# A change to a kernel

A Trainium2 kernel in raw Bass. Each change is traced through the code before it is run; then its result is given, and at the end why.

## The inputs

The reference program's inputs, by name, type and shape:

~~~text
L0_attn_x: float32 [4, 1024, 512]
L0_attn_Wq: float32 [512, 512]
L0_attn_Wk: float32 [512, 512]
L0_attn_Wv: float32 [512, 512]
L0_attn_Wo: float32 [512, 512]
L0_attn_rms_w: float32 [512]
L0_ffn_W_syn: float32 [2048, 512]
L0_ffn_b_syn: float32 [2048]
L0_ffn_W_out: float32 [512, 2048]
L0_ffn_b_out: float32 [512]
L0_ffn_gamma: float32 [512]
L0_ffn_beta: float32 [512]
~~~

## The kernel

This version passes the check below. Parts that the changes do not touch are left out, as marked.

~~~python
from contextlib import ExitStack
import concourse.bass as bass
from concourse import mybir
F32 = mybir.dt.float32
F16 = mybir.dt.float16
BF16 = mybir.dt.bfloat16
I32 = mybir.dt.int32
ALU = mybir.AluOpType
ACT = mybir.ActivationFunctionType
AX = mybir.AxisListType
P = 128
E = 512
H, DH = 16, 32
# ... lines 14 to 16 left out
NB = N // P
# ... lines 18 to 34 left out
def build(nc, x, Wq, Wk, Wv, Wo, rms_w, W_syn, b_syn, W_out, b_out, gamma, beta,
          t_rot, t_dmask, t_qdec, t_kdec, t_rc, t_keep, t_ident, t_iota, out):
    ctx = ExitStack()
    with ctx:
# ... lines 39 to 74 left out
        dump_x, dump_y = (area2[:, 4608 + 256 * n:4864 + 256 * n].bitcast(BF16) for n in range(2))
        qk = area2[:, 0:2048].rearrange("p (r n) -> p r n", r=2)
        v = sb("v", [P, 2, E], F32)
        Pr = sb("Pr", [P, 2, 4, P], F32)
        unused = Pr.rearrange("p r j c -> p (r j c)").bitcast(F16)
        pair_c = sb("pair_c", [P, 2 * E], F32)
        rt = pair_c[:, 0:E]
        vd = pair_c[:, E:2 * E]
        hl = sb("hl", [P, 2, N], F16)
        xrn = sb("xrn", [P, RING, 2, E], F32)
        xr, xn = xrn[:, :, 0, :], xrn[:, :, 1, :]
        xhl = sb("xhl", [P, 2, E], F16)
        xT = sb("xT", [P, 2, 2 * KB, P], F16)
        pair_a = sb("pair_a", [P, 2 * E], F32)
        aT = pair_a[:, 0:E].rearrange("p (g c) -> p g c", g=HG)
        sq = pair_a[:, E:2 * E].rearrange("p (g c) -> p g c", g=HG)
        weighed = [Pr[:, 0], Pr[:, 1], aT, sq]
        state = sb("state", [P, P], F32)
        kvs = sb("kvs", [P, P], F32)
        pair_b = sb("pair_b", [P, 2 * E], F32)
        y, o = pair_b[:, 0:E], pair_b[:, E:2 * E]
        cand = sb("cand", [P, 2, SEGS * 8], F32)
        top = sb("top", [P, RANKS], F32)
        sel = sb("sel", [P, RANKS], F32)
        st6 = sb("st6", [P, 2, 6], F32)
        seed6 = sb("seed6", [P, 4, 6], F32)
        c = sb("c", [P, 64], F32)
        names = {}
        def col(name, n=1):
            k = names.setdefault(name, sum(m for m in widths.values()))
            widths.setdefault(name, n)
            return c[:, k:k + n]
        widths = {}
        mv, ve, r256, nm = col("mv", 2), col("ve"), col("r256"), col("nm")
        mvD, veD, rD = col("mvD", 2), col("veD"), col("rD")
        mrD = col("mrD")
        veR, rstdR = col("veR"), col("rstdR")
        evenR, backR, unitsR = (col(k) for k in ("evenR", "backR", "unitsR"))
        mhalf, half = col("mhalf"), col("half")
        xsum, xmean, xvar, eps_x = (col(k) for k in ("xsum", "xmean", "xvar", "eps_x"))
        ysum, ymean, yvar, eps_y = (col(k) for k in ("ysum", "ymean", "yvar", "eps_y"))
        none_left, crowded = col("none_left"), col("crowded")
        nt0, nt1, pre, nt2, t2 = (col(k) for k in ("nt0", "nt1", "pre", "nt2", "t2"))
        s1, s2, s3, rank, val, m8, fail, thr = (col(k) for k in ("s1", "s2", "s3", "rank", "val", "m8", "fail", "thr"))
        ndh, noff, vq = col("ndh"), col("noff"), col("vq")
        gs, so, ppp = col("gs"), col("so"), col("ppp")
        scale_syn, scale_out = col("scale_syn"), col("scale_out")
        fb8 = col("fb8", 8)
        tops = col("tops", 5)
        wo_back, wo_units, out_units = col("wo_back"), col("wo_units"), col("out_units")
        failed = fail.bitcast(BF16)[:, 0:1]
        failint = sb("failint", [P, 1], I32)
        pc = sb("pc", [P, 64], F32)
        rmsw = sb("rmsw", [P, KB], F32)
        syn_thr, out_thr = (pc[:, 21:22], pc[:, 22:23]), (pc[:, 46:47], pc[:, 47:48])
        bs16 = cand[:, 1, 0:N // P]
        halfrows = [m.bitcast(F16) for m in (pair_a, pair_b, pair_c)]
        signs_a, signs_b, _ = halfrows
        woutT32 = woutT.rearrange("p b n -> p (b n)").bitcast(F32)
        syn_in = [woutT32[:, 0:N], woutT32[:, N:2 * N], area1[:, 0:N], area1[:, N:2 * N]]
        out_in = [hl.rearrange("p a n -> p (a n)").bitcast(F32), area1[:, 3 * N:4 * N], syn_in[0], syn_in[1]]
        qkv_in = area2.rearrange("p (m b d) -> p m b d", m=3, b=KB)
        slot3, slot4 = (xrn[:, n].rearrange("p a n -> p (a n)").bitcast(F16) for n in (3, 4))
        syn_t = [hl[:, 0, :], hl[:, 1, :], slot3, unused]
        syn_other = [signs_a, signs_b, signs_a, slot4]
        out_t = [slot4, slot4, slot4, slot3]
        halves_3 = [ahl.rearrange("p a g c -> p (a g c)"), xhl.rearrange("p a n -> p (a n)")]
        proj = [pb("proj0"), pb("proj1")]
        rows4 = ctx.enter_context(nc.psum_tensor("rows4", [P, HG * 512], F32))[:]
        sbank = [rows4[:, i * 512:(i + 1) * 512] for i in range(HG)]
        p_av = sbank[3]
        p_ffn, p_wo = pb("p_ffn"), pb("p_wo")
        heads_out = rows4.rearrange("p (i n) -> p i n", i=HG)[:, :, 0:P]
        dmask4 = dmask.rearrange("p (b i) c -> p i b c", i=HG)
        flips = {1: [sbank[1], sbank[2], p_av, p_ffn], 3: [sbank[1], sbank[2], p_av, p_ffn]}
        x_flips = [[sbank[1], sbank[2]], [p_av, sbank[0]]]
        half_ffn = [p_ffn[:, 0:E // 2], p_av[:, 0:E // 2]]
        h_flips = [proj[0], proj[1], sbank[1], sbank[2]]
        rowsums = {"syn": p_wo[:, 8:12], "out": p_wo[:, 16:20]}
        S = {k: sem(k) for k in (
            *(f"{w}_loaded{q}" for w in ("syn", "out") for q in range(4)), *(f"qkv_loaded{m}" for m in range(3)),
            "synT0", "synT2", "syn_flip", "syn_flat1", "syn_flat3", "x_flip", *(f"outT{q}" for q in range(4)),
            "ident_loaded", "ident16_ready", "rot_loaded", "b_loaded", "bb_loaded", "rows_loaded", "tables_loaded", "dmask_loaded", "wo_loaded", "constants",
            "qkv_abs", "row_ready", "row_top", "row_all", "qkv_scale", "qkv_whi0", "qkv_whi1", "qkv_whi2", "qkv_wlo",
            "bsyn_max", "bout_ready", "syn_abs", "syn_absv", "syn_sum", "syn_thr", "syn_sign", "syn_tern",
            "out_abs", "out_sum", "out_mean", "out_thr", "out_sign", *(f"out_tern{q}" for q in range(4)), "gb_scale", "gb_ready", "wo_scaled", "wo_abs", "wo_factor", "wo_high", "wo_low", "spread", "spread_root",
            "x_loaded0", "x_loaded1", "ln_stat", "r256_ready", "nm_ready", "xn_ready", "xh_ready", "xl_ready", "xT_ready",
            "qkv_done", "z_done", "qkv_out", "z_out", "rot_step", "vd_ready", "beta_added", "xnb_ready",
            "qT_joined", "qTd_ready", "qk_hi", "qk_lo", "qST", "kST", "scores_done", "P_ready", "inter_done", "av_done",
            "aT_ready", "units_ready", "wo_seeded", "ffn_seeded", "diag_ready", "factors_spread", "an_ready", "ah_ready", "al_ready", "sq_ready", "kv_done", "ss_done", "veR_ready", "rstdR_ready", "even_ready", "rest_step", "row_units", "wo_done", "att_added",
            "sq_sum", "kvs_ready", "state_ready",
            "guess_step", "guess_ready", "sum1", "sum2", "sum3", "nt_step", "w_out", "seg_done", "top_step",
            "hq_ready", "hq_flip", "hq_high", "hq_low", "half_stat", "t_ready", "fail_ready", "fail_all", "fail_count", "general", "thr_ready", "h_ready", "hi_ready", "lo_ready", "hiT", "loT",
            "ffn_done", "y_ready", "yst", "rD_ready", "yn_ready", "yg_ready", "out_ready", "out_stored", "seed", "passed")}
        block = ctx.enter_context(nc.Block())
        class Tile:
            def __init__(self, i, k):
                self.n = i * 2 + k
                self.par = k % 2
                self.half = i + k // 2
        def wait(eng, name, tile, per, n):
            value = tile.n * per + n
            if value <= 0:
                return
            eng.wait_ge(S[name], value)
        def carried(n):
            return n - (n + CHUNKS - 1) // CHUNKS
        def kept(n):
            return n - n // CHUNKS
        def scaled(n):
            return carried(n) - n // CHUNKS
        def wait_for(eng, name, value):
            if value > 0:
                eng.wait_ge(S[name], value)
        def has_state(t):
            return t.n % CHUNKS > 0
        def leaves_state(t):
            return t.n % CHUNKS < CHUNKS - 1
        def apart(eng):
            eng.sem_inc(S["passed"], 1)
        def slot(ring, t):
            return ring[:, t.n % RING, :]
        def run_steps(eng, step):
            for s in range(NT - 1):
                step(eng, s // 2, s % 2)
        def net(d):
            return slot(xn, d) if d.n >= NT - 3 else y
        def final(d):
            return slot(xn, d) if d.n >= NT - 3 else o
        def turn(b, n):
            return (0, 1, 3, 2)[n] if b.n == 0 else n
        T28, T29, T30, T31 = Tile(NT // 2 - 2, 0), Tile(NT // 2 - 2, 1), Tile(NT // 2 - 1, 0), Tile(NT // 2 - 1, 1)
        def stage(i, p, k):
            t = Tile(i, p + k)
            return t if 0 <= t.n < NT else None
        @block.sync
        def _(sp):
            def rows(vector, n):
                return vector.rearrange("(a n) -> a n", a=1).broadcast_to([P, n])
            def load(dst, src, name):
                sp.dma_start(dst, src).then_inc(S[name], 16)
            def load_x(n):
                load(xr[:, n % RING, :], x[n * P:(n + 1) * P, :], f"x_loaded{n % 2}")
            def load_out(q):
# ... lines 219 to 223 left out
            def load_wo():
                for k in range(4):
                    for chunks, first in ((slice(k, 4), 32 * k), (slice(0, k), P * (4 - k))):
                        n = chunks.stop - chunks.start
                        if n:
                            rows32 = slice(32 * k, 32 * k + 32)
                            load(wo_in[rows32, chunks, :], bass.AP(Wo.tensor, first * E, [[E, 32], [160 * E, n], [1, E]]), "wo_loaded")
                            weights = bass.AP(rms_w.tensor, first % P * KB + first // P, [[KB, 32], [32 * KB + 1, n]])
                            sp.dma_start(rmsw[rows32, chunks], weights,
# ... lines 233 to 329 left out
        def _(act):
# ... lines 331 to 409 left out
            def state_scaled(t):
                wait_for(act, "state_ready", kept(t.n))
# ... lines 412 to 414 left out
                for g in range(HG):
                    head = slice(g * DH, (g + 1) * DH)
                    nc.scalar.activation(kvs[:, head], state[:, head], ACT.Copy,
                                         scale=rc[:, t.n % CHUNKS, g:g + 1]).then_inc(S["kvs_ready"], 1)
            def search_begun(t):
                wait(act, "guess_ready", t, 1, 1)
                nc.scalar.activation(pre, nt0, ACT.Identity, bias=noff).then_inc(S["nt_step"], 1)
# ... lines 422 to 503 left out
            def first_count(t):
                wait(act, "guess_ready", t, 1, 1)
                wait(act, "z_out", t, 4, 4)
                wait(act, "av_done", t, 1, 0)
                nc.scalar.activation(unused, z[:, t.par, :], ACT.Sign, bias=nt0, accum_out=s1).then_inc(S["sum1"], 1)
# ... lines 509 to 528 left out
            def attention_out(t):
# ... lines 530 to 533 left out
                nc.scalar.activation(sq, heads_out, ACT.Square).then_inc(S["sq_ready"], 1)
# ... lines 535 to 578 left out
            def step(act, i, p):
# ... lines 580 to 602 left out
                if has_state(t) and leaves_state(t):
# ... lines 604 to 650 left out
        def _(pool):
# ... lines 652 to 655 left out
            nc.gpsimd.memset(state, 0.0).then_inc(S["constants"], 1)
# ... lines 657 to 665 left out
            def biases(a):
                wait(pool, "xl_ready", a, 1, 1)
                nc.gpsimd.tensor_tensor(slot(xn, a), slot(xn, a), boutx, ALU.add).then_inc(S["xnb_ready"], 1)
                if a.n == 0:
                    nc.gpsimd.tensor_tensor(slot(xr, a), slot(xr, a), bet, ALU.add).then_inc(S["beta_added"], 1)
# ... lines 671 to 682 left out
            def rotary_added(b):
# ... lines 684 to 686 left out
                nc.gpsimd.tensor_tensor(q4[:, :, :, 0:8], q4[:, :, :, 0:8], r4, ALU.add).then_inc(S["rot_step"], 1)
# ... lines 688 to 694 left out
            def q_joined(t):
                wait(pool, "qST", t, 16, 16)
                wait_for(pool, "inter_done", carried(t.n))
                nc.gpsimd.tensor_tensor(qTd, qkT[:, 0, 0], qkT[:, 0, 1], ALU.add).then_inc(S["qT_joined"], 1)
            def v_decayed(t):
# ... lines 700 to 703 left out
                nc.gpsimd.tensor_tensor(vd.rearrange("p (h e) -> p h e", h=H),
                                        v[:, t.par, :].rearrange("p (h e) -> p h e", h=H),
                                        kdec.unsqueeze(2).to_broadcast([P, H, DH]), ALU.mult).then_inc(S["vd_ready"], 1)
# ... lines 707 to 727 left out
            def root_of_squares(u):
                wait(pool, "veR_ready", u, 1, 1)
                nc.gpsimd.tensor_tensor(rstdR, veR, mhalf, ALU.pow).then_inc(S["rstdR_ready"], 1)
# ... lines 731 to 744 left out
            def squares_added(t):
                wait(pool, "sq_ready", t, 1, 1)
                nc.gpsimd.tensor_tensor(sq[:, 0:2, :], sq[:, 0:2, :], sq[:, 2:4, :], ALU.add).then_inc(S["sq_sum"], 1)
                wait(pool, "sq_sum", t, 2, 1)
                nc.gpsimd.tensor_tensor(sq[:, 0, :], sq[:, 0, :], sq[:, 1, :], ALU.add).then_inc(S["sq_sum"], 1)
# ... lines 750 to 752 left out
            def out_added(d):
# ... lines 754 to 757 left out
                nc.gpsimd.tensor_tensor(final(d), net(d), slot(xr, d), ALU.add).then_inc(S["out_ready"], 1)
            def out_threshold():
                pool.wait_ge(S["out_mean"], 1)
                nc.gpsimd.tensor_scalar(out_thr[0], scale_out, 1e-8, 0.5, ALU.add, ALU.mult).then_inc(S["out_thr"], 1)
                pool.wait_ge(S["out_thr"], 1)
                nc.gpsimd.tensor_scalar(out_thr[1], out_thr[0], -1.0, 1.0, ALU.mult, ALU.mult).then_inc(S["out_thr"], 1)
            def step(pool, i, p):
# ... lines 765 to 769 left out
                if leaves_state(t):
# ... lines 771 to 834 left out
        def _(pe):
# ... lines 836 to 858 left out
            def syn_flipped(q):
                for g in range(4):
                    if q == 3:
                        pe.wait_ge(S["syn_flat1"], g + 1)
                    for k in range(KB):
                        at = slice(g * E + k * P, g * E + (k + 1) * P)
                        for n, signs in enumerate((syn_other[q], syn_t[q])):
                            pe.wait_ge(S["syn_sign"], q - 1 + n + 1)
                            last = nc.tensor.matmul(flips[q][g][:, k * P:(k + 1) * P], signs[:, at], ident16,
                                                    start=n == 0, stop=n == 1)
                    last.then_inc(S["syn_flip"], 1)
            def x_flipped(a):
                for l, name in enumerate(("xh_ready", "xl_ready")):
                    wait(pe, name, a, 1, 1)
                    for k in range(KB):
                        last = nc.tensor.matmul(x_flips[a.n][l][:, k * P:(k + 1) * P], xhl[:, l, k * P:(k + 1) * P],
                                                ident16, start=True, stop=True)
                    last.then_inc(S["x_flip"], 1)
            def projection(b, n, between=None):
# ... lines 878 to 902 left out
                for m, (k, w) in enumerate(pairs):
# ... lines 904 to 907 left out
                    last = nc.tensor.matmul(bank, xT[:, b.par, k, :], w, start=m == 0, stop=m == len(pairs) - 1)
                last.then_inc(S["qkv_done" if n < 3 else "z_done"], 1)
            def prologue():
                first, second = Tile(0, 0), Tile(0, 1)
                pe.wait_ge(S["ident_loaded"], 16)
                pe.wait_ge(S["constants"], 7)
                pe.wait_ge(S["ident16_ready"], 1)
                x_flipped(first)
                row_flipped(0)
                row_spread(0)
                row_flipped(1)
                row_spread(1)
                def third_row():
                    row_flipped(2)
                    row_spread(2)
                projection(first, 0, third_row)
                x_flipped(second)
                projection(first, 1)
                row_flipped(3)
                projection(first, 2)
                projection(second, 0)
                sums_spread("syn")
                projection(second, 1)
                pe.wait_ge(S["syn_thr"], 1)
                row_spread(3)
                syn_flipped(1)
                projection(second, 2)
                projection(first, 3)
                syn_flipped(3)
                projection(first, 4)
                projection(first, 6)
                row_flipped(4)
                projection(first, 5)
                row_spread(4)
            def rows32(n):
                return slice(32 * n, 32 * n + 32)
            def head_out(b, i):
                return sbank[i][rows32((i - b) % 4), 0:P]
            def scores(t):
                wait(pe, "qST", t, 16, 16)
                wait(pe, "kST", t, 16, 16)
                wait(pe, "sq_ready", t, 1, 0)
                wait_for(pe, "state_ready", kept(t.n))
                wait(pe, "veR_ready", t, 1, 0)
                wait(pe, "fail_count", t, 1, 0)
                wait(pe, "an_ready", t, 1, 0)
                for b in range(HG):
                    for l, m in ((0, 0), (0, 1), (1, 0)):
                        for i in range(HG):
                            last = nc.tensor.matmul(sbank[i][:, b * P:(b + 1) * P], qkT[rows32(i), 1, l, b, :],
                                                    qkT[rows32(i), 0, m, b, :], start=l + m == 0, stop=l == 1)
                last.then_inc(S["scores_done"], 1)
            def values(t):
                wait(pe, "P_ready", t, 4, 4)
                for b in range(HG):
                    for i in range(HG):
                        h = 4 * b + i
                        last = nc.tensor.matmul(head_out(b, i), v[:, t.par, h * DH:(h + 1) * DH], weighed[i][:, b, :],
                                                start=not has_state(t), stop=True, skip_group_check=True)
                last.then_inc(S["av_done"], 1)
            def earlier_values(t):
                wait_for(pe, "qTd_ready", carried(t.n + 1))
                wait_for(pe, "state_ready", kept(t.n))
                wait(pe, "P_ready", t, 4, 4)
                for b in range(HG):
                    for i in range(HG):
                        last = nc.tensor.matmul(head_out(b, i), state[rows32(i), b * DH:(b + 1) * DH], qTd[rows32(i), b, :],
                                                start=True, stop=False, skip_group_check=True)
                last.then_inc(S["inter_done"], 1)
            def state_added(t):
                wait_for(pe, "vd_ready", kept(t.n + 1))
                wait(pe, "sq_ready", t, 1, 1)
                for h in range(H):
                    b, i = h // 4, h % 4
                    last = nc.tensor.matmul(sbank[2][rows32(i), b * DH:(b + 1) * DH],
                                            qk[:, t.par, E + h * DH:E + (h + 1) * DH],
                                            vd[:, h * DH:(h + 1) * DH], start=True, stop=True)
                last.then_inc(S["kv_done"], 1)
            def failures(u):
                wait(pe, "fail_ready", u, 1, 1)
                wait(pe, "sq_ready", u, 1, 1)
                nc.tensor.matmul(sbank[1][:, 0:1], ones16, failed, start=True, stop=True).then_inc(S["fail_all"], 1)
            def factors_spread(u):
                wait(pe, "diag_ready", u, 1, 1)
                nc.tensor.matmul(sbank[2][:, P:2 * P], ones16, diag, start=True, stop=True).then_inc(S["factors_spread"], 1)
            def network_high(d, between=None, at=10):
                wait(pe, "hiT", d, 16, 16)
                wait(pe, "ffn_seeded", d, 1, 0)
                for k in range(NB):
                    if k == at and between:
                        between()
                    nc.tensor.matmul(p_ffn, hT[:, k, :], woutT[:, k, :], start=False, stop=False, skip_group_check=True)
            def first_network(u):
                d = Tile(0, 0)
                wait(pe, "hiT", d, 16, 16)
                for q in (0, 2, 3):
                    pe.wait_ge(S[f"outT{q}"], 16)
                for k in range(2 * NB):
                    if k == 6:
                        squares_summed(u)
                    if k == 7:
                        failures(u)
                    if k == NB:
                        wait(pe, "loT", d, 16, 16)
                    for cols in (slice(0, P), slice(2 * P, E)):
                        nc.tensor.matmul(p_ffn[:, cols], hT[:, k, :], woutT[:, k % NB, cols],
                                         start=k == 0 and cols.start == 0, stop=False, skip_group_check=True)
                pe.wait_ge(S["outT1"], 16)
                for k in range(2 * NB):
                    last = nc.tensor.matmul(p_ffn[:, P:2 * P], hT[:, k, :], woutT[:, k % NB, P:2 * P],
                                            start=False, stop=k == 2 * NB - 1, skip_group_check=True)
                last.then_inc(S["ffn_done"], 1)
            def network_low(d, between=None):
                wait(pe, "loT", d, 16, 16)
                for k in range(NB):
                    if k == 4 and between:
                        between()
                    last = nc.tensor.matmul(p_ffn, hT[:, NB + k, :], woutT[:, k, :], start=False, stop=k == NB - 1,
                                            skip_group_check=True)
                last.then_inc(S["ffn_done"], 1)
            def attention_projected(u, between=None):
                wait(pe, "ah_ready", u, 1, 1)
                if u.n == 0:
                    pe.wait_ge(S["wo_low"], 1)
                    pe.wait_ge(S["out_mean"], 1)
                wait(pe, "wo_seeded", u, 1, 0)
                terms = [(l, w, g) for l, w in ((0, 0), (0, 1), (1, 0)) for g in range(HG)]
                for m, (l, w, g) in enumerate(terms):
                    if l and g == 0 and between:
                        between()
                    if l and g == 0:
                        wait(pe, "al_ready", u, 1, 1)
                    last = nc.tensor.matmul(p_wo, ahl[:, l, g, :], wo[:, w, g, :], start=m == 0 and u.n == 0,
                                            stop=m == len(terms) - 1, skip_group_check=True)
                last.then_inc(S["wo_done"], 1)
            def squares_summed(t):
                wait(pe, "sq_sum", t, 2, 2)
                nc.tensor.matmul(sbank[0][:, 0:1], sq[:, 0, :], ones[:, 0:1], start=True, stop=True).then_inc(S["ss_done"], 1)
            def step(pe, i, p):
                b, t, u, d = (stage(i, p, k) for k in (1, 0, -1, -2))
                if u and u.n == 0:
                    failures(u)
                if d and d.n == 0:
                    first_network(u)
                elif d:
                    network_high(d, lambda: failures(u))
                    network_low(d)
                if b.n > 1:
                    if t.n > 2:
                        factors_spread(u)
                    for n in range(3):
                        projection(b, n)
                        if n == 0 and t.n <= 2:
                            factors_spread(u)
                scores(t)
                projection(b, 3)
                if t.n == 0:
                    sums_spread("out")
                if u:
                    attention_projected(u)
                projection(b, 4)
                if has_state(t):
                    earlier_values(t)
                values(t)
                projection(b, 5)
                if leaves_state(t):
                    state_added(t)
                projection(b, 6)
                if t.n != 1:
                    squares_summed(t)
            def last_failures():
                wait(pe, "fail_ready", T31, 1, 1)
                wait(pe, "veR_ready", T31, 1, 1)
                nc.tensor.matmul(sbank[0][:, 1:2], ones16, failed, start=True, stop=True).then_inc(S["fail_all"], 1)
            def last_sums():
                wait(pe, "sq_ready", T31, 1, 1)
                factors_spread(T31)
            def last_flipped(q):
                pe.wait_ge(S["hq_ready"], q + 1)
                wait(pe, "z_out", T31, 4, 4)
                wait(pe, "P_ready", T31, 4, 4)
                for k in range(4):
                    last = nc.tensor.transpose(h_flips[q][:, k * P:(k + 1) * P],
                                               z[:, 1, (4 * q + k) * P:(4 * q + k + 1) * P], ident)
                last.then_inc(S["hq_flip"], 1)
            def last_network(q, name):
                pe.wait_ge(S[name], q + 1)
                wait(pe, "y_ready", T31, 1, 0)
                at = NB if name == "hq_low" else 0
                for k in range(4 * q, 4 * q + 4):
                    for l in range(2):
                        network_half(at, k, l)
            def network_half(at, k, l):
                return nc.tensor.matmul(half_ffn[l], hT[:, at + k, :], woutT[:, k, l * E // 2:(l + 1) * E // 2],
                                        start=at + k == 0, stop=at + k == 2 * NB - 1)
            def last_halves():
                pe.wait_ge(S["hq_low"], 4)
                for l in range(2):
                    for at in (0, NB):
                        for k in range(NB - 4, NB):
                            last = network_half(at, k, l)
                    last.then_inc(S["ffn_done"], 1)
            def last_steps():
                network_high(T29, lambda: failures(T30))
                network_low(T29)
                factors_spread(T30)
                scores(T31)
                attention_projected(T30)
                earlier_values(T31)
                values(T31)
                network_high(T30, lambda: squares_summed(T31), 11)
                last_failures()
                network_low(T30, last_sums)
                attention_projected(T31, lambda: last_flipped(0))
                last_flipped(1)
                last_network(0, "hq_high")
                last_network(0, "hq_low")
                last_network(1, "hq_high")
                last_flipped(2)
                last_network(1, "hq_low")
                last_flipped(3)
                last_network(2, "hq_high")
                last_network(2, "hq_low")
                last_halves()
            prologue()
            run_steps(pe, step)
            last_steps()
        @block.vector
        def _(dve):
            done = [0]
            def then(ins):
                done[0] += 1
                ins.then_inc(S["seed"], 1)
                dve.wait_ge(S["seed"], done[0])
            def pow2(dst, src):
                then(nc.vector.tensor_scalar(dst.bitcast(I32), src.bitcast(I32), 0x7F800000, None, ALU.bitwise_and))
            def ternary(src, dst, scratch, thr):
                then(nc.vector.tensor_scalar(scratch, src, thr[0], 2.0, ALU.is_gt, ALU.mult))
# ... lines 1146 to 1181 left out
            def wo_factor():
# ... lines 1183 to 1186 left out
                then(nc.vector.tensor_scalar(wo_back, pc[:, 60:61], 1.0 / (AS * WS), None, ALU.mult))
# ... lines 1188 to 1201 left out
            def mean_abs(w, c1, scale, thr):
# ... lines 1203 to 1205 left out
                then(nc.vector.tensor_scalar(thr[0], scale, 1e-8, 0.5, ALU.add, ALU.mult))
                nc.vector.tensor_scalar(thr[1], thr[0], -1.0, None, ALU.mult).then_inc(S[f"{w}_thr"], 1)
                dve.wait_ge(S[f"{w}_thr"], 1)
            def syn_weights():
# ... lines 1210 to 1213 left out
                then(nc.vector.scalar_tensor_tensor(pc[:, 42:43], scale_syn, float(E), p_wo[:, 3:4], ALU.mult, ALU.add))
# ... lines 1215 to 1225 left out
            def row_stats(a):
# ... lines 1227 to 1231 left out
                nc.vector.tensor_scalar(ve, mv[:, 1:2], LN_EPS, 1.0 / (XS * XS), ALU.add, ALU.mult).then_inc(S["ln_stat"], 2)
# ... lines 1233 to 1235 left out
            def z_chunk(b, n):
# ... lines 1237 to 1239 left out
                nc.vector.scalar_tensor_tensor(z[:, b.par, n * 512:(n + 1) * 512], proj[(b.par + 3 + turn(b, n)) % 2], gs,
                                               gb[:, n * 512:(n + 1) * 512], ALU.mult, ALU.add).then_inc(S["z_out"], 1)
# ... lines 1242 to 1244 left out
            def prologue():
                first, second = Tile(0, 0), Tile(0, 1)
                row_stats(first)
                dve.wait_ge(S["ident_loaded"], 16)
                nc.vector.tensor_copy(ident16, ident).then_inc(S["ident16_ready"], 1)
                row_shift(first)
                row_stats(second)
                for l in range(2):
                    dve.wait_ge(S["x_flip"], l + 1)
                    nc.vector.tensor_copy(xT[:, 0, KB * l:KB * (l + 1), :].rearrange("p k t -> p (k t)"),
                                          x_flips[0][l]).then_inc(S["xT_ready"], 8)
                wait(dve, "xh_ready", first, 1, 1)
                row_shift(second)
                qkv_weights()
                syn_weights()
                dve.wait_ge(S["tables_loaded"], 5 * 16)
                dve.wait_ge(S["gb_ready"], 1)
                for n in (0, 1, 3, 2):
                    z_chunk(first, n)
                    wait(dve, "z_out", first, 4, turn(first, n) + 1)
                    then(nc.vector.bn_stats(seed6[:, n, :], z[:, 0, n * 512:(n + 1) * 512]))
                    if n == 3:
                        row_topped(4)
                then(nc.vector.bn_aggr(pc[:, 50:52], seed6))
                nc.vector.tensor_scalar(pc[:, 52:53], pc[:, 51:52], 1e-30, None, ALU.max).then_inc(S["spread"], 1)
                dve.wait_ge(S["spread_root"], 1)
                then(nc.vector.tensor_scalar(ndh, pc[:, 55:56], -0.5 / 359.4, None, ALU.mult))
                then(nc.vector.tensor_scalar(noff, pc[:, 55:56], -0.5 / 359.4 * (N - 2 * (TOPK - AIM)), None, ALU.mult))
                then(nc.vector.tensor_scalar(pc[:, 56:57], pc[:, 50:51], -1.0, None, ALU.mult))
                nc.vector.scalar_tensor_tensor(nt0, pc[:, 55:56], -1.2816, pc[:, 56:57], ALU.mult,
                                               ALU.add).then_inc(S["guess_ready"], 1)
                wo_factor()
            def wo_high():
                dve.wait_ge(S["wo_factor"], 1)
                nc.vector.tensor_scalar(wo[:, 0], wo_in, pc[:, 58:59], None, ALU.mult).then_inc(S["wo_high"], 1)
            def wo_low():
                dve.wait_ge(S["wo_high"], 1)
                dve.wait_ge(S["wo_factor"], 1)
                nc.vector.scalar_tensor_tensor(wo[:, 1], wo_in, pc[:, 58:59], wo[:, 0], ALU.mult,
                                               ALU.subtract).then_inc(S["wo_low"], 1)
            def ternary_of_signs(q, n):
                dve.wait_ge(S["out_sign"], n)
                if q < 3:
                    nc.vector.tensor_tensor(out_t[q], out_t[q], signs_b, ALU.add).then_inc(S[f"out_tern{q}"], 1)
                else:
                    for l in range(2):
                        part = out_t[q][:, l * N // 2:(l + 1) * N // 2]
                        nc.vector.tensor_tensor(part, part, halves_3[l], ALU.add).then_inc(S["out_tern3"], 1)
            def probs(t, i):
                wait(dve, "scores_done", t, 1, 1)
                if i < 2:
                    wait(dve, *(("sum2", t, 1, 1) if t.n == NT - 1 else ("sum3", t, 1, 1)))
                else:
                    wait(dve, "al_ready", t, 1, 0)
                    wait(dve, "ss_done", t, 1, 0)
                nc.vector.scalar_tensor_tensor(weighed[i], sbank[i].rearrange("p (b c) -> p b c", b=HG), ppp, dmask4[:, i],
                                               ALU.mult, ALU.mult).then_inc(S["P_ready"], 1)
            def attention_added(u):
                wait(dve, "wo_done", u, 1, 1)
                if u.n == 0:
                    wait(dve, "beta_added", u, 1, 1)
                nc.vector.scalar_tensor_tensor(slot(xr, u), p_wo, backR, slot(xr, u), ALU.mult,
                                               ALU.add).then_inc(S["att_added"], 1)
            def even_factor(u):
                wait(dve, "rstdR_ready", u, 1, 1)
                nc.vector.tensor_scalar(evenR.bitcast(I32), rstdR.bitcast(I32), 0x7F800000, None,
                                        ALU.bitwise_and).then_inc(S["even_ready"], 1)
            def row_factors(u):
                wait(dve, "even_ready", u, 1, 1)
                nc.vector.reciprocal(backR, evenR).then_inc(S["rest_step"], 1)
                wait(dve, "rest_step", u, 2, 1)
                if u.n == 0:
                    dve.wait_ge(S["wo_factor"], 1)
                nc.vector.scalar_tensor_tensor(backR, rstdR, backR, wo_back, ALU.mult, ALU.mult).then_inc(S["rest_step"], 1)
                wait(dve, "rest_step", u, 2, 2)
                nc.vector.reciprocal(unitsR, backR).then_inc(S["row_units"], 1)
            def attention_normalised(u):
                wait(dve, "factors_spread", u, 1, 1)
                wait(dve, "aT_ready", u, 1, 1)
                spread = sbank[2][:, P:2 * P].unsqueeze(1).to_broadcast([P, HG, P])
                nc.vector.scalar_tensor_tensor(aT, spread, AS, aT, ALU.mult, ALU.mult).then_inc(S["an_ready"], 1)
            def segments(t, k):
                wait(dve, "w_out", t, 1, 1)
                wait(dve, "top_step", t, 12, 0)
                for n in range(4 * k, 4 * k + 4):
                    nc.vector.max(cand[:, 0, 8 * n:8 * n + 8], masked[:, n * SEG:(n + 1) * SEG]).then_inc(S["seg_done"], 1)
            def flags(u, counted):
                wait(dve, "fail_all", u, 1, 1)
                nc.vector.tensor_copy(failint[0:1, 0:1], counted).then_inc(S["fail_count"], 1)
            def state_moved(u):
                wait_for(dve, "kv_done", kept(u.n + 1))
                kp = keep[:, u.n % CHUNKS:u.n % CHUNKS + 1]
                if not has_state(u):
                    nc.vector.tensor_scalar(state, sbank[2][:, 0:P], kp, None, ALU.mult).then_inc(S["state_ready"], 1)
                    return
                wait_for(dve, "kvs_ready", HG * scaled(u.n + 1))
                nc.vector.scalar_tensor_tensor(state, sbank[2][:, 0:P], kp, kvs, ALU.mult, ALU.add).then_inc(S["state_ready"], 1)
            def mean_square(u):
                wait(dve, "ss_done", u, 1, 1)
                nc.vector.tensor_scalar(veR, sbank[0][:, 0:1], 1.0 / E, LN_EPS, ALU.mult, ALU.add).then_inc(S["veR_ready"], 1)
            def threshold(u):
                wait(dve, "fail_count", u, 1, 1)
                missed = dve.value_load(failint[0:1, 0:1])
                with dve.If(missed > 0):
                    wait(dve, "seg_done", u, 16, 16)
                    nc.vector.tensor_copy(masked, z[:, u.par, :]).then_inc(S["general"], 1)
                    with dve.Fori(0, TOPK // 8) as r:
                        dve.wait_ge(S["general"], u.n * FB + r * 2 + 1)
                        apart(dve)
                        nc.vector.max(fb8, masked).then_inc(S["general"], 1)
                        dve.wait_ge(S["general"], u.n * FB + r * 2 + 2)
                        apart(dve)
                        nc.vector.match_replace(masked, fb8, masked, -BIG).then_inc(S["general"], 1)
                    dve.wait_ge(S["general"], u.n * FB + FB - 2)
                    apart(dve)
                    nc.vector.max(fb8, masked).then_inc(S["general"], 1)
                    dve.wait_ge(S["general"], u.n * FB + FB - 1)
                    nc.vector.tensor_copy(val, fb8[:, TOPK % 8 - 1:TOPK % 8]).then_inc(S["general"], 1)
                with dve.Else():
                    dve.sem_inc(S["general"], FB)
                dve.wait_ge(S["general"], u.n * FB + FB)
                nc.vector.tensor_scalar(thr, val, 0.0, None, ALU.max).then_inc(S["thr_ready"], 1)
            def next_guess(u):
                nc.vector.tensor_scalar(vq, val, -0.25, None, ALU.mult).then_inc(S["guess_step"], 1)
                wait(dve, "guess_step", u, 1, 1)
                nc.vector.scalar_tensor_tensor(nt0, nt0, 0.75, vq, ALU.mult, ALU.add).then_inc(S["guess_ready"], 1)
            def hidden(u, dst):
                wait(dve, "thr_ready", u, 1, 1)
                nc.vector.scalar_tensor_tensor(dst, z[:, u.par, :], thr, z[:, u.par, :], ALU.is_ge,
                                               ALU.mult).then_inc(S["h_ready"], 1)
            def network_out(d):
                wait(dve, "ffn_done", d, 1, 1)
                if d.n == 0:
                    wait(dve, "xnb_ready", d, 1, 1)
                if d.n < NT - 3:
                    wait(dve, "out_ready", d, 1, 0)
                if d.n == 0:
                    dve.wait_ge(S["out_tern1"], 1)
                wait(dve, "yst", d, 4, 0)
                nc.vector.scalar_tensor_tensor(net(d), p_ffn, so, slot(xn, d), ALU.mult, ALU.add,
                                               accum_out=ysum).then_inc(S["y_ready"], 1)
            def below(t):
                wait(dve, "nt_step", t, 5, 5)
                if t.n == 0:
                    dve.wait_ge(S["wo_low"], 1)
                nc.vector.scalar_tensor_tensor(masked, z[:, t.par, :], t2, z[:, t.par, :], ALU.is_le,
                                               ALU.mult).then_inc(S["w_out"], 1)
            def selection(t, between=None):
                wait(dve, "sum3", t, 1, 1)
                nc.vector.tensor_scalar(rank, s3, -0.5, TOPK - N / 2, ALU.mult, ALU.add).then_inc(S["top_step"], 1)
                wait(dve, "seg_done", t, 16, 16)
                nc.vector.tensor_reduce(m8, cand[:, 0, :].rearrange("p (s k) -> p s k", k=8)[:, :, 7], AX.X,
                                        ALU.max).then_inc(S["top_step"], 1)
                for r in range(RANKS // 8):
                    if r == 2 and between:
                        between()
                    nc.vector.max(top[:, 8 * r:8 * r + 8], cand[:, r % 2, :]).then_inc(S["top_step"], 1)
                    if r < RANKS // 8 - 1:
                        wait(dve, "top_step", t, 12, 3 + 2 * r)
                        nc.vector.match_replace(cand[:, (r + 1) % 2, :], top[:, 8 * r:8 * r + 8], cand[:, r % 2, :],
                                                -BIG).then_inc(S["top_step"], 1)
                        wait(dve, "top_step", t, 12, 4 + 2 * r)
                wait(dve, "top_step", t, 12, 9)
                nc.vector.scalar_tensor_tensor(sel, iota, rank, top, ALU.is_equal, ALU.mult,
                                               accum_out=val).then_inc(S["top_step"], 1)
                wait(dve, "top_step", t, 12, 10)
                nc.vector.tensor_scalar(none_left, val, 0.0, None, ALU.is_le).then_inc(S["top_step"], 1)
                nc.vector.tensor_scalar(crowded, m8, val, None, ALU.is_gt).then_inc(S["top_step"], 1)
                wait(dve, "top_step", t, 12, 12)
                nc.vector.tensor_scalar(failed, none_left, crowded, None, ALU.max).then_inc(S["fail_ready"], 1)
            def initial_step():
                t, b, a = Tile(0, 0), Tile(0, 1), Tile(1, 0)
                row_stats(a)
                wo_high()
                row_shift(a)
                wo_low()
                below(t)
                segments(t, 0)
                segments(t, 1)
                dve.wait_ge(S["dmask_loaded"], 16)
                probs(t, 0)
                probs(t, 1)
                z_chunk(b, 0)
                probs(t, 2)
                probs(t, 3)
                segments(t, 2)
                ternary_of_signs(2, 2)
                z_chunk(b, 1)
                segments(t, 3)
                ternary_of_signs(3, 5)
                selection(t)
                z_chunk(b, 2)
            def following_step():
                t, b, a, u = Tile(0, 1), Tile(1, 0), Tile(1, 1), Tile(0, 0)
                row_stats(a)
                attention_normalised(u)
                ternary_of_signs(0, 7)
# ... lines 1442 to 1463 left out
            def step(dve, i, p):
# ... lines 1465 to 1469 left out
                if t.n > 2:
                    if leaves_state(u):
                        state_moved(u)
                    mean_square(u)
                flags(u, sbank[1][0:1, 0:1])
# ... lines 1475 to 1511 left out
            def last_steps():
# ... lines 1513 to 1515 left out
                flags(T30, sbank[1][0:1, 0:1])
# ... lines 1517 to 1538 left out
                flags(T31, sbank[0][0:1, 1:2])
# ... lines 1540 to 1550 left out
                last = net(T31)
                dve.wait_ge(S["xnb_ready"], 2)
                for l in range(2):
                    part = last[:, l * E // 2:(l + 1) * E // 2]
                    wait(dve, "ffn_done", T31, 1, l + 1)
                    nc.vector.scalar_tensor_tensor(part, half_ffn[l], so, part, ALU.mult, ALU.add).then_inc(S["y_ready"], 1)
# ... lines 1557 to 1562 left out
                nc.vector.tensor_scalar(veD, mvD[:, 1:2], LN_EPS * XS * XS, None, ALU.add).then_inc(S["half_stat"], 1)
                nc.vector.scalar_tensor_tensor(last, last, mvD[:, 0:1], gam, ALU.subtract, ALU.mult).then_inc(S["t_ready"], 1)
# ... lines 1565 to 1567 left out
                nc.vector.scalar_tensor_tensor(last, last, rD, slot(xr, T31), ALU.mult, ALU.add).then_inc(S["out_ready"], 1)
# ... lines 1569 to 1573 left out
def tables():
    import numpy as np
    f = np.float32
    freq = (f(1.0 / 1024.0) ** np.linspace(0.0, 1.0, DH // 4, dtype=f)).astype(f)
# ... lines 1578 to 1587 left out
    qdec = np.repeat(rg.T, DH, axis=0)[:, :, None] ** (i[None, None, :] + 1.0)
    kdec = r[None, :] ** (127.0 - i[:, None])
    keep = np.tile((np.arange(CHUNKS) < CHUNKS - 1).astype(f), (P, 1))
    rc = keep[:, :, None] * np.repeat(rg.T ** 128.0, DH, axis=0)[:, None, :]
# ... lines 1592 to 1617 left out
~~~

## The check

Each version is built for the chip and then run in the instruction-level simulator with its race detector on. The run must end, and the outputs must be finite and agree with the reference within bounds. A version can fail by a data race, a semaphore race, a deadlock, NaN or inf, wrong values, a read of memory that it has not written, or a refusal by the build. The simulator fills memory that was never written with NaN and refuses most reads of bytes that still belong to an earlier tile.

## Change 1, to the kernel above

~~~diff
--- before.py
+++ after.py
@@ -144,6 +144,7 @@
         sbank = [rows4[:, i * 512:(i + 1) * 512] for i in range(HG)]
         p_av = sbank[3]
         p_ffn, p_wo = pb("p_ffn"), pb("p_wo")
+        state_sum = sbank[2][:, 2 * P:3 * P]
         heads_out = rows4.rearrange("p (i n) -> p i n", i=HG)[:, :, 0:P]
         dmask4 = dmask.rearrange("p (b i) c -> p i b c", i=HG)
         flips = {1: [sbank[1], sbank[2], p_av, p_ffn], 3: [sbank[1], sbank[2], p_av, p_ffn]}
@@ -976,10 +977,10 @@
                 last.then_inc(S["inter_done"], 1)
             def state_added(t):
                 wait_for(pe, "vd_ready", kept(t.n + 1))
-                wait(pe, "sq_ready", t, 1, 1)
+                wait(pe, "P_ready", t, 4, 4)
                 for h in range(H):
                     b, i = h // 4, h % 4
-                    last = nc.tensor.matmul(sbank[2][rows32(i), b * DH:(b + 1) * DH],
+                    last = nc.tensor.matmul(state_sum[rows32(i), b * DH:(b + 1) * DH],
                                             qk[:, t.par, E + h * DH:E + (h + 1) * DH],
                                             vd[:, h * DH:(h + 1) * DH], start=True, stop=True)
                 last.then_inc(S["kv_done"], 1)
@@ -1068,10 +1069,10 @@
                 projection(b, 4)
                 if has_state(t):
                     earlier_values(t)
+                if leaves_state(t):
+                    state_added(t)
                 values(t)
                 projection(b, 5)
-                if leaves_state(t):
-                    state_added(t)
                 projection(b, 6)
                 if t.n != 1:
                     squares_summed(t)
@@ -1335,10 +1336,10 @@
                 wait_for(dve, "kv_done", kept(u.n + 1))
                 kp = keep[:, u.n % CHUNKS:u.n % CHUNKS + 1]
                 if not has_state(u):
-                    nc.vector.tensor_scalar(state, sbank[2][:, 0:P], kp, None, ALU.mult).then_inc(S["state_ready"], 1)
+                    nc.vector.tensor_scalar(state, state_sum, kp, None, ALU.mult).then_inc(S["state_ready"], 1)
                     return
                 wait_for(dve, "kvs_ready", HG * scaled(u.n + 1))
-                nc.vector.scalar_tensor_tensor(state, sbank[2][:, 0:P], kp, kvs, ALU.mult, ALU.add).then_inc(S["state_ready"], 1)
+                nc.vector.scalar_tensor_tensor(state, state_sum, kp, kvs, ALU.mult, ALU.add).then_inc(S["state_ready"], 1)
             def mean_square(u):
                 wait(dve, "ss_done", u, 1, 1)
                 nc.vector.tensor_scalar(veR, sbank[0][:, 0:1], 1.0 / E, LN_EPS, ALU.mult, ALU.add).then_inc(S["veR_ready"], 1)
~~~

### Trace

1. The hunks, in order.
 - Hunk 1 adds `state_sum = sbank[2][:, 2 * P:3 * P]`, fp32 columns 256..383 of the third bank of `rows4`.
 - Hunk 2, `state_added`: the output moves from columns 0..127 to `state_sum`, and the `sq_ready` wait (t, 1, 1) becomes `P_ready` (t, 4, 4).
 - Hunk 3, PE `step`: `state_added(t)` moves from after `projection(b, 5)` to between `earlier_values(t)` and `values(t)`.
 - Hunk 4, `state_moved`: both reads take `state_sum`.

2. Shape and bank. `sbank[i]` is 512 fp32 columns, 2048 bytes, one bank. `state_sum` is [128, 128], and head h=4b+i lands at partitions 32i..32i+31, columns 256+32b..287+32b. The largest ends at column 383, so it is in bounds. VectorE reads it as its only PSUM tensor input, which is legal.

3. Does `state_added` overwrite scores still being read? `scores(t)` fills columns 0..511 of `sbank[2]`, and `probs(t, 2)` reads all of them. Each `probs` increments `P_ready`; four per tile. For t=0 the wait is 4, for t=5 it is 24. This closes the overwrite of 256..383.

4. Does it overwrite head outputs, now that the `sq_ready` wait is gone? `heads_out` takes `[:, :, 0:P]`, columns 0..127 of each bank. `factors_spread` uses 128..255. The data bytes are disjoint from 256..383. The next `scores` waits for `sq_ready` of the previous tile and `state_ready` at `kept(t.n)`, so the sum is consumed before its columns are rewritten.

5. Can the earlier position deadlock? `vd_ready` comes from Pool's `v_decayed`. Its waits are left out, but a `leaves_state(t)` branch stands near the top of Pool's `step`. The printed lines show no cycle.

6. What do the written-bits do? Take t.n=1, with `has_state` true and `leaves_state` true if CHUNKS exceeds 2. `earlier_values` issues `start=True, stop=False` to `head_out(b, i) = sbank[i][rows32((i - b) % 4), 0:P]`. For i=2, b=0,1,2,3 gives quadrants 2,1,0,3. Each start clears only its own quadrant and then sets bits for columns 0..127, so after the loop all four quadrants of `sbank[2]` hold partial sums with set bits.

7. Next on the same engine come the 16 matmuls of `state_added`, each `start=True`, with i=0..3 covering quadrants 0..3 of `sbank[2]`. According to the Trainium skill's PSUM page, a matmul with the first flag clears the bits of the whole 2 KiB bank in the quadrants it writes, not only its own columns, and leaves data intact. After h=3 the bits of columns 0..127 are clear in every quadrant of this bank.

8. Then `values(t)` runs with `start=not has_state(t)`, which is False for t.n=1. In banks 0, 1 and 3 the bits are set and it adds. In `sbank[2]` the bits of 0..127 are clear, so it overwrites. Heads 2, 6, 10 and 14 lose the term state times `qTd`. In the old order `state_added` followed `values`, so no open sum crossed it.

9. Other trips. At t.n=0 `earlier_values` is not run and `values` starts afresh; its starts clear bits over `state_sum` but not its data, and nothing accumulates there. A middle tile such as t.n=5, where both conditions hold, repeats the loss. T31 in `last_steps` calls no `state_added`, so it is unharmed. The state itself is right; only the output loses the inter-chunk term.

10. Is there a new bank overlap? Before, `kv_done` implied `sq_ready`, so `state_moved` on VectorE followed ScalarE's Square over `heads_out`. Now both may read `sbank[2]` at different columns. `z_chunk` work placed after `values` may delay VectorE past the matmuls, but says nothing of ScalarE. The start of VectorE's `step` is left out, so a read-read bank collision is possible, not shown.

11. `state_added` lacks `skip_group_check` while a sum is open in its bank. The opening matmuls skip the check, so a refusal is not established by the printed lines.

12. Weighing: the cleared bits are certain on every schedule, since PE order is fixed, and the numbers stay finite. A quarter of the heads lose their history before normalisation, which should exceed the bounds. The bank overlap and the group check are only possible. The forecast is wrong values.

Verdict before the run: it gives wrong values (chance of passing: 4 in 100).

### Result

The version failed with a data race.

~~~text
PsumBankConflict: PSUM bank conflict (core 0): DVE READ(rows4) and the earlier Activation READ(rows4) both use PSUM bank 4, partitions 0-31, and nothing orders them: the earlier instruction is Activation instruction #122 and engine DVE is only synchronized with Activation instructions through #109.
Prior Instruction I-997 : ACT Activation wait:S[ss_done]>=2 out=[dt.float32@pair_a_set+512:[[1024, 128], [1, 512]]] in=[dt.float32@rows4_set:[[2048, 128], [512, 4], [1, 128]], 0, 1, 0] func=ActivationFunctionType.Square  update:S[sq_ready]++1
Current Instruction I-13189 : DVE TensorScalarPtr wait:S[kvs_ready]>=8 out=[dt.float32@state_set:[[128, 128], [1, 128]]] in=[dt.float32@rows4_set+1280:[[2048, 128], [1, 128]], dt.float32@keep_set+2:[[8, 128], [1, 1]], dt.float32@kvs_set:[[128, 128], [1, 128]]] op0=AluOpType.mult reverse0=False op1=AluOpType.add reverse1=False apply_transpose=False is_tensor_scalar_addr=False is_scalar_tensor_tensor=True is_tensor_tensor_scan=False negate_second_output=False  update:S[state_ready]++1
~~~

## Trying a fix

Step 10 found the clash: tile 2's `Square` I-997 (Activation #122; DVE synced through #109) and `state_moved`'s I-13189 read bank 4. `state_moved` must wait for `sq_ready`. Steps 6 to 8 hold too: `state_added` must precede the starts of `earlier_values`, outside the open sum.

~~~diff
--- before.py
+++ after.py
@@ -1068,8 +1068,8 @@
                     attention_projected(u)
                 projection(b, 4)
+                if leaves_state(t):
+                    state_added(t)
                 if has_state(t):
                     earlier_values(t)
-                if leaves_state(t):
-                    state_added(t)
                 values(t)
                 projection(b, 5)
@@ -1335,4 +1335,5 @@
             def state_moved(u):
                 wait_for(dve, "kv_done", kept(u.n + 1))
+                wait(dve, "sq_ready", u, 1, 1)
                 kp = keep[:, u.n % CHUNKS:u.n % CHUNKS + 1]
                 if not has_state(u):
~~~

The wait restores the order that `kv_done` used to carry: Square, and through it likely `av_done`, precede the read of `state_sum` and the rewrite of `state`. It adds no cycle, since the old `kv_done` needed `sq_ready`. The starts of `earlier_values` now clear only bits over the finished sum. The risk is a left-out wait on `kv_done` that relied on it to imply `av_done` or `inter_done`. A pass is more likely than not. Chance of passing: 82 in 100.

The patched version passed the check.

The pass confirms that the two edits together satisfy the check; the patched version was not run on a chip. The patch cures the fault: the wait orders the bank's readers, and `state_added` stays ahead of `values`. `state_moved` gives up starting before the Square. For the steps with `t.n > 2`, placing it after `mean_square(u)` would also supply that order. The try says that `state_added` must precede the starts of `earlier_values`; the rule would equally let it follow `values`, where it stood before the change. No run tested the hunk in `step` alone, or the wait alone. That `sq_ready` implies `av_done` rests on left-out lines, as the forecast's "likely" says.

## Why change 1 failed

The deciding rule is that two engines may not read one PSUM bank and quadrant unordered, even at different columns; the PSUM page of the Trainium skill agrees. Before the change, PE waited for `sq_ready` (t, 1, 1) in `state_added`, so `kv_done` told VectorE that the Square had finished. `P_ready` is VectorE's own increment, made before that tile's Square, and does not carry it.

The second rule is that no `start=True` matmul may fall between the opening and closing of another sum in its bank and quadrant.

On a chip the PSUM page measured ScalarE read against VectorE read in one bank and quadrant, disjoint columns included: `PSUM_COLLISION` and mostly wrong data when they overlap. Whether they overlap here was not run.

The trace in hindsight. Step 10 found the reported pair but stopped at "a read-read bank collision is possible, not shown". Step 4 had already closed the removed `sq_ready` wait on disjoint columns, testing bytes where the rule goes by bank and quadrant. Step 12 then ranked the missing order below the values. A race detector asks whether a wait orders the pair, not whether delays keep it apart. The printed `state_moved` waits only on `kv_done` and `kvs_ready`, and the new `state_added` only on `vd_ready` and `P_ready`. None of these names tile t's Square. The place of `state_scaled` in ScalarE's order and the start of VectorE's `step` are left out, and each could have supplied the order; the message, with VectorE synchronized only through Activation instruction #109, shows that neither did.

Steps 6 to 8 stand by the PSUM page. The first run stopped on the race, before any outputs were compared, so that loss of values was not seen. The patched version avoids it, because `state_added` now comes before `earlier_values` opens its sums. Those later starts clear bits over `state_sum`, whose sum is finished, and leave its data.

To carry over. When a change replaces a wait or moves a PSUM result within its bank, list every engine pair the old wait ordered through later semaphores, and test each by bank and quadrant, reads against reads included. Also check whether a `start=True` matmul now falls between the opening and closing of another sum in that bank.
